# A change to a kernel

A Trainium2 kernel in raw Bass. Each change is traced through the code before it is run; then its result is given, and at the end why.

## The inputs

From the reference program:

~~~python
kernel_name = 'mk_vit_tower_d1_tok_img768_r4_be7ed4'
~~~

The reference program's inputs, by name, type and shape:

~~~text
x: float32 [64, 224, 224, 3]
L0_tok_W: float32 [768, 192]
L0_tok_b: float32 [192]
L0_attn_Wq: float32 [192, 192]
L0_attn_Wk: float32 [192, 192]
L0_attn_Wv: float32 [192, 192]
L0_attn_Wproj: float32 [192, 192]
L0_ffn_Wr: float32 [192, 8]
L0_ffn_w1: float32 [8, 192, 768]
L0_ffn_w3: float32 [8, 192, 768]
L0_ffn_w2: float32 [8, 768, 192]
L0_ffn_s1: float32 [192, 768]
L0_ffn_s3: float32 [192, 768]
L0_ffn_s2: float32 [768, 192]
~~~

## The kernel

This version passes the check below. Parts that the changes do not touch are left out, as marked.

~~~python
from contextlib import ExitStack
import numpy as np
import concourse.bass as bass
from concourse import mybir
ALU = mybir.AluOpType
ACT = mybir.ActivationFunctionType
AX = mybir.AxisListType
F32 = mybir.dt.float32
F16 = mybir.dt.float16
U32 = mybir.dt.uint32
I32 = mybir.dt.int32
B, GRID, PATCH = 64, 14, 16
S = GRID * GRID
N = B * S
D, NH, HD = 192, 12, 16
DP = PATCH * PATCH * 3
KP = DP // 128
TP = S // 2
UT = 4 * TP
UNITS = N // UT
PER = N // 128
# ... lines 22 to 29 stand in the diff
VW = HD + 1
SCORE_SCALE = float(np.sqrt(2.0)) / 4.0
QK_SCALE = 2.0 ** 5
QW = 64
# ... lines 34 to 40 stand in the diff
LAST = FAR - HELD
PACKED = LAST + S
MASKED = LAST + NEAR
# ... lines 44 to 47 left out
class Tally:
    def __init__(self):
        self.base, self.n = 0, 0
    def step(self, ins, sem):
        self.n += 1
        ins.then_inc(sem, 1)
# ... lines 54 to 58 left out
        self.base, self.n = self.start + j * per, 0
    def leave(self, trips):
        assert self.n == self.per, (self.n, self.per)
        self.base, self.n = self.start + trips * self.per, 0
# ... lines 63 to 73 left out
NB = 2
PAIRS = 2 * NH // 2
LAG = 4
# ... lines 77 to 86 stand in the diff
        return sum(1 for p in TURNS[kind] if p % NB == pos % NB and p < before)
    earlier = {"pro": (), "first": ("pro",), "mid": ("pro", "first"), "last": ("pro", "first"),
               "end": ("pro", "first", "last")}[kind]
# ... lines 90 to 109 left out
def image_rows(ap, u, b):
    rows = ap[bass.ds(u * UT, UT), :].rearrange("(i r) d -> r i d", r=S)
# ... lines 112 to 122 left out
def turn_near(nc, out, rows, ident):
    return nc.tensor.transpose(out, rows[:, 0:128], ident)
def turn_far(nc, out, rows, ident):
    nc.tensor.transpose(out, rows[:, D - 128:D], ident)
    return nc.tensor.transpose(out[0:D - 128], rows[:, 128:D], ident)
# ... lines 128 to 132 left out
def attention(nc, dram):
    with ExitStack() as ctx:
        def sb(name, shape, dt=F32):
            return ctx.enter_context(nc.sbuf_tensor(name, shape, dt))
        def sem(name):
            return ctx.enter_context(nc.semaphore(name))
        def ps(name):
            return ctx.enter_context(nc.psum_tensor(name, [128, 512], F32))
# ... lines 141 to 147 left out
        ident = sb("ident", [128, 128])
# ... lines 149 to 164 left out
        weights = sb("weights", [128, 4, 2, PACKED])
# ... lines 166 to 171 left out
        x2 = [sb(f"x2_{s}", [128, 4, D]) for s in range(2)]
# ... lines 173 to 196 left out
        constants = ((w_tok, "w_tok"), (bias, "bias"), (w_qkv, "w_qkv"), (w_proj, "w_proj"),
                     (w_route, "w_route"), (rope, "rope"), (ident, "ident"), (causal, "causal"))
        @block.sync
        def _(sp):
# ... lines 201 to 203 left out
            def turn(kind, u, prior, slot):
# ... lines 205 to 215 left out
                        sp.dma_start(image_rows(dram["x2"], u - 1, b), tile_rows(x2[prev], b)).then_inc(rows_out[prev], 16)
                if kind in ("pro", "first", "mid"):
# ... lines 218 to 223 left out
                    for b in range(2):
                        held = v_held[prev][HELD * b:HELD * b + HELD, :, b, :]
                        part = v[prev][0:HELD].rearrange("p (i b) h d -> p i b (h d)", b=2)[:, :, b, :]
# ... lines 227 to 332 left out
            def step(ins):
                chain.step(ins, vec)
# ... lines 335 to 484 left out
        def _(pool):
# ... lines 486 to 498 left out
            def turn(kind, u, prior, slot):
                pairs, has_next, has_prev = parts_of(kind)
                for n in range(PAIRS):
                    if pairs:
                        cross(u, n, kind == "first" and n == 0)
                    if n == 3 and has_next:
                        root(0, root_number(kind, u, 0))
                    if n == 5 and has_prev:
                        root(1, root_number(kind, u, 1))
            turns(pool, turn)
        @block.tensor
        def _(pe):
# ... lines 511 to 516 left out
            def turn(kind, u, prior, slot):
                prev = 1 - slot
                pairs, has_next, has_prev = parts_of(kind)
                def room(pos):
                    before = fills(kind, u, pos) - 1
# ... lines 522 to 538 left out
                def transpose_qk(g):
                    pos = QKT[g]
                    out = halfwords(room(pos))
                    for i in range(2):
                        for t, (to, rows) in enumerate(zip(TILE_AT, TILE_ROWS)):
                            at = (2 * g + i) * 2 * QW
                            src = qk[0:rows, t].rearrange("p a x -> p (a x)")[:, at:at + 2 * QW]
# ... lines 546 to 548 left out
                for n in range(PAIRS):
# ... lines 550 to 558 left out
                    if n < 4 and has_next:
                        if n == 0:
                            pe.wait_ge(patches_in[prev], 16 * (prior + 2) if kind == "mid" else 16)
                        pos, at = TOK[n // 2], n % 2 * D
# ... lines 563 to 613 left out
            def scores(kind, u, n, qk_t):
                image, at = n // (PAIRS // 2), 2 * (n % (PAIRS // 2))
                if kind != "first" or n >= 2:
                    pe.wait_ge(copied_out, PAIRS * u + n - 1)
                first = image * S
# ... lines 619 to 633 left out
            def attend(kind, u, n, v, held):
                image, at = n // (PAIRS // 2), 2 * (n % (PAIRS // 2))
# ... lines 636 to 639 left out
                for c, head in enumerate((at, at + 1)):
# ... lines 641 to 644 left out
                    nc.tensor.matmul(out[HELD:128, 0, head, :], w[:, LAST + HELD:MASKED], near, start=True, stop=True)
                    nc.tensor.matmul(out[0:HELD, 1, head, :], w[:, MASKED:MASKED + HELD], near, start=False, stop=True)
                    nc.tensor.matmul(out[HELD:FAR, 1, head, :], w[:, MASKED + HELD:PACKED], near, start=True, stop=False)
# ... lines 648 to 654 stand in the diff
        def sb(name, shape, dt=F32):
            return ctx.enter_context(nc.sbuf_tensor(name, shape, dt))
        def sem(name):
            return ctx.enter_context(nc.semaphore(name))
        full3 = [128, E, PER]
        probs, first, second, keep, key, scratch, running, carry = (
            sb(n, full3) for n in ("probs", "first_choice", "second_choice", "keep", "key", "scratch", "running", "carry"))
        top, norm, best, w1, w2 = (sb(n, [128, PER]) for n in ("top", "norm", "best", "w1", "w2"))
        before = sb("before", [128, 128])
# ... lines 664 to 670 stand in the diff
        reached = sb("reached", [128, TRIALS, 8 * CUT], F16)
        level = sb("level", [128, 2], I32)
        levels = sb("levels", [128, E, 2], I32)
# ... lines 674 to 677 left out
        offset = ctx.enter_context(nc.psum_tensor("offset", [128, 2, 512], F32))
        (logits_in, bits_in, consts_in, entry_in, shifted, powered, vec, keyed, keys_out, keys_in, compared, totalled,
         settled, level_out, levels_in, enlarged, ranked, summed, spacer) = map(sem, (
             "logits_in", "bits_in", "route_consts_in", "entry_in", "shifted", "powered", "route_steps", "keyed", "keys_out",
# ... lines 682 to 688 stand in the diff
            for dst, src in constants:
                sp.dma_start(dst[:], dram[src]).then_inc(consts_in, 16)
            sp.dma_start(bits[:], dram["bits"]).then_inc(bits_in, 16)
            sp.dma_start(entry[:], dram["entry"]).then_inc(entry_in, 16)
# ... lines 693 to 698 left out
            sp.dma_start(dram["level"], level[:]).then_inc(level_out, 16)
            sp.wait_ge(level_out, 16)
            each = dram["level"].rearrange("(e c) x -> c e x", c=CHUNKS)[0:1]
            sp.dma_start(levels[:], each.to_broadcast([128, E, 2])).then_inc(levels_in, 16)
            sp.wait_ge(T.raw_in, 48)
        @block.scalar
        def _(act):
            act.wait_ge(shifted, 1)
            nc.scalar.activation(probs[:], probs[:], ACT.Exp).then_inc(powered, 1)
            act.wait_ge(T.raw_in, 48)
            weights_hi(nc, T, 0)
        @block.gpsimd
        def _(pool):
            n = 0
            for w_lo in T.w_lo:
                for lo in w_lo[0:2]:
                    n += 1
                    nc.gpsimd.memset(lo[D - 128:128, INNER:2 * INNER], 0.0).then_inc(enlarged, 1)
                    pool.wait_ge(enlarged, n)
            pool.wait_ge(T.weights_hi, 3)
            for raw, hi, lo, last in lower_parts(T, 0):
                nc.gpsimd.tensor_scalar(raw, raw, WEIGHT_SCALE, None, ALU.mult).then_inc(enlarged, 1)
                pool.wait_ge(enlarged, n + 1)
                ins = nc.gpsimd.tensor_tensor(lo, raw, hi, ALU.subtract).then_inc(enlarged, 1)
                pool.wait_ge(enlarged, n + 2)
                n += 2
                if last:
                    pool.sem_inc(T.weights_lo, 1)
        @block.tensor
        def _(pe):
# ... lines 729 to 737 left out
            pe.wait_ge(compared, TRIALS * ROUNDS + 1)
            total_of(0)
# ... lines 740 to 746 stand in the diff
            def step(ins):
                chain.step(ins, vec)
                dve.wait_ge(vec, chain.value)
            def tt(out, a, b, op):
                step(nc.vector.tensor_tensor(out, a, b, op))
            def ts(out, a, s1, s2, op0, op1=None):
                step(nc.vector.tensor_scalar(out, a, s1, s2, op0, op1) if op1 is not None
                     else nc.vector.tensor_scalar(out, a, s1, None, op0))
# ... lines 755 to 770 left out
            def count_from(t, op, level):
                nc.vector.tensor_scalar(reached[:, t], by_expert[:], level.bitcast(F32), None, op).then_inc(compared, 1)
            def ranks(n, src):
                nc.vector.tensor_tensor_scan(flat(running), flat(carry), flat(src), 0.0, ALU.mult, ALU.add).then_inc(ranked, 1)
# ... lines 775 to 780 stand in the diff
            nc.vector.tensor_tensor(probs[:], probs[:], per_token(top), ALU.subtract).then_inc(shifted, 1)
            dve.wait_ge(powered, 1)
            fold(norm, probs, ALU.add)
            step(nc.vector.reciprocal(norm[:], norm[:]))
            tt(probs[:], probs[:], per_token(norm), ALU.mult)
            dve.wait_ge(consts_in, 16 * len(constants))
# ... lines 787 to 798 left out
            nc.vector.scalar_tensor_tensor(key[:], scratch[:], -1.0, key[:], ALU.add, ALU.add).then_inc(keyed, 1)
# ... lines 800 to 806 left out
            with dve.Fori(0, ROUNDS) as i:
# ... lines 808 to 815 left out
                dve.sem_inc(spacer, 1)
                for t in range(TRIALS):
                    step(nc.vector.copy_predicated(level[:, 0:1], enough[:, t:t + 1], trial[:, t:t + 1]))
                    if t < TRIALS - 1:
                        dve.sem_inc(spacer, 1)
# ... lines 821 to 831 left out
            tt(place[:], room, offset[:, 0, 0:E], ALU.subtract)
            tt(running[:], running[:], per_expert(place[:]), ALU.is_le)
# ... lines 834 to 840 stand in the diff
            for c, choice in enumerate((first, second)):
# ... lines 842 to 852 stand in the diff
    pass
def ffn_weights(ctx, nc):
    def sb(name, shape, dt=F32):
# ... lines 856 to 865 stand in the diff
def ffn_units(ctx, nc, T):
    def sb(name, shape, dt=F32):
        return ctx.enter_context(nc.sbuf_tensor(f"ffn_{name}", shape, dt))
    T.tokens_near_hi = sb("tokens_near_hi", [128, ST], F16)
    T.tokens_near_lo = sb("tokens_near_lo", [128, ST], F16)
    T.tokens_far = sb("tokens_far", [128, ST], F16)
    T.silu = sb("silu", [128, 2, ST])
    T.hidden = sb("hidden", [128, 2, ST])
    T.hidden_hi = [sb(f"hidden_hi{s}", [128, MI, ST], F16) for s in range(2)]
    T.hidden_lo = [sb(f"hidden_lo{s}", [128, MI, ST], F16) for s in range(2)]
    T.gate, T.up, T.out = (
        [ctx.enter_context(nc.psum_tensor(f"ffn_{name}{b}", [128, 512], F32)) for b in range(2)]
        for name in ("gate", "up", "out"))
    (T.gated, T.silued, T.multiplied, T.hi_ready, T.lo_ready, T.out_full, T.out_used, T.tokens_hi, T.tokens_lo) = (
        ctx.enter_context(nc.semaphore(n)) for n in (
            "gated", "silued", "multiplied", "hi_ready", "lo_ready", "out_full", "out_used", "tokens_hi", "tokens_lo"))
def load_weights(sp, dram, T, e):
    for dst, src in zip(T.raw, ("w1", "w3", "w2")):
# ... lines 884 to 890 stand in the diff
    for n, parts in enumerate(((near, far), (near, far), (whole,))):
        for part in parts:
            yield T.raw[n][part], T.w_hi[ws][n][part], T.w_lo[ws][n][part], part is parts[-1]
def weights_lo(nc, T, ws):
    for raw, hi, lo, last in lower_parts(T, ws):
        ins = nc.vector.scalar_tensor_tensor(lo, raw, WEIGHT_SCALE, hi, ALU.mult, ALU.subtract)
        if last:
            ins.then_inc(T.weights_lo, 1)
def tokens_hi(nc, T, near, far, n):
    nc.scalar.activation(T.tokens_near_hi[:, 0:n], near, ACT.Copy, scale=TOKEN_SCALE).then_inc(T.tokens_hi, 1)
    nc.scalar.activation(T.tokens_far[:, 0:n], far, ACT.Copy, scale=TOKEN_SCALE).then_inc(T.tokens_hi, 1)
def tokens_lo(nc, dve, T, g, near, far, n):
    dve.wait_ge(T.tokens_hi, 2 * g + 2)
    nc.vector.scalar_tensor_tensor(T.tokens_near_lo[:, 0:n], near, TOKEN_SCALE, T.tokens_near_hi[:, 0:n],
                                   ALU.mult, ALU.subtract).then_inc(T.tokens_lo, 1)
    nc.vector.scalar_tensor_tensor(T.tokens_far[D - 128:128, 0:n], far, TOKEN_SCALE, T.tokens_far[D - 128:128, 0:n],
                                   ALU.mult, ALU.subtract).then_inc(T.tokens_lo, 1)
def tensor_unit(nc, pe, T, g, ws, n):
    pe.wait_ge(T.tokens_lo, 2 * g + 6)
    for m in range(MI):
        pe.wait_ge(T.multiplied, MI * g + m + 1)
        near = slice(m * 128, (m + 1) * 128)
        far = slice(INNER + m * 128, INNER + (m + 1) * 128)
        for out, hi, lo in ((T.gate[m % 2], T.w_hi[ws][0], T.w_lo[ws][0]), (T.up[m % 2], T.w_hi[ws][1], T.w_lo[ws][1])):
            out = out[:, 0:n]
            near_hi, near_lo, far_both = T.tokens_near_hi[:, 0:n], T.tokens_near_lo[:, 0:n], T.tokens_far[:, 0:n]
            nc.tensor.matmul(out, hi[:, near], near_hi, start=True, stop=False)
            nc.tensor.matmul(out, hi[:, near], near_lo, start=False, stop=False)
            nc.tensor.matmul(out, lo[:, near], near_hi, start=False, stop=False)
            nc.tensor.matmul(out, hi[:, far], far_both, start=False, stop=False)
            last = nc.tensor.matmul(out, lo[:, far], far_both, start=False, stop=True)
# ... lines 922 to 928 stand in the diff
        for c, (at, rows) in enumerate(tiles[n * per:(n + 1) * per]):
            out = T.out[n][0:rows, c * D:(c + 1) * D]
            for m in range(MI):
                hi, lo = T.hidden_hi[slot][:, m, at:at + rows], T.hidden_lo[slot][:, m, at:at + rows]
                nc.tensor.matmul(out, hi, w_hi[:, m, :], start=(m == 0), stop=False)
                nc.tensor.matmul(out, hi, w_lo[:, m, :], start=False, stop=False)
                last = nc.tensor.matmul(out, lo, w_hi[:, m, :], start=False, stop=(m == MI - 1))
        last.then_inc(T.out_full, 1)
def scalar_unit(nc, act, T, g, slot, n):
    def hi(m):
        act.wait_ge(T.multiplied, MI * g + m + 3)
        nc.scalar.copy(T.hidden_hi[slot][:, m, 0:n], T.hidden[:, m % 2, 0:n]).then_inc(T.hi_ready, 1)
    for m in range(MI):
        act.wait_ge(T.gated, MI * g + m + 1)
        act.wait_ge(T.multiplied, MI * g + m + 1)
        nc.scalar.activation(T.silu[:, m % 2, 0:n], T.gate[m % 2][:, 0:n], ACT.Silu,
                             scale=1.0 / (TOKEN_SCALE * WEIGHT_SCALE)).then_inc(T.silued, 1)
# ... lines 946 to 952 stand in the diff
                                ALU.subtract).then_inc(T.lo_ready, 1)
    for m in range(MI):
        dve.wait_ge(T.silued, MI * g + m + 1)
        dve.wait_ge(T.lo_ready, MI * g + m + 1)
        nc.vector.scalar_tensor_tensor(T.hidden[:, m % 2, 0:n], T.up[m % 2][:, 0:n],
                                       HIDDEN_SCALE / (TOKEN_SCALE * WEIGHT_SCALE), T.silu[:, m % 2, 0:n],
# ... lines 959 to 992 stand in the diff
        def sem(name):
            return ctx.enter_context(nc.semaphore(name))
        ffn_units(ctx, nc, T)
        x_t = [sb(f"x_t{s}", [128, 2, ST]) for s in range(2)]
        base = [sb(f"base{s}", [128, 4, D]) for s in range(2)]
        sums = [sb(f"sums{s}", [128, 4, D]) for s in range(2)]
        rows = [sb(f"tokens{s}", [128, 4, D]) for s in range(2)]
        done = [sb(f"done{s}", [128, 4, D]) for s in range(2)]
        ids = [sb(f"ids{s}", [128, 4, 2], U32) for s in range(2)]
        kept = [sb(f"kept{s}", [128, 4, 2], U32) for s in range(2)]
        ident = sb("ident2", [128, 128])
        turned = [ctx.enter_context(nc.psum_tensor(f"turned{k}", [128, 512], F32)) for k in range(2)]
# ... lines 1005 to 1019 stand in the diff
                sp.dma_start(x_t[slot][:, :, 0:n], columns(dram["x2_t"], g * ST, n)).then_inc(xt_in[slot], 16)
                sp.wait_ge(T.out_used, 2 * g)
                sp.sem_inc(load_spacer, 1)
                sp.dma_start(base[slot][:, 0:len(tiles), :], shared_rows(dram["h2"], g, tiles))\
                  .then_inc(base_in[slot], 16)
# ... lines 1025 to 1052 stand in the diff
            for t in range(PER):
                for c in range(2):
                    n = 2 * t + c
                    if t:
                        pool.wait_ge(dispatched[c], 16 * t)
                        pool.sem_inc(spacer, 1)
                    nc.gpsimd.indirect_dma_start(
                        out=dram["table"][:, :],
                        out_offset=bass.IndirectOffsetOnAxis(ap=slot_of[:, n:n + 1], axis=0),
# ... lines 1062 to 1101 stand in the diff
            pool.sem_inc(spacer, 1)
            scatter(XUNITS - 1, 1)
            pool.wait_ge(scattered[1], 64 * XUNITS // 2)
        @block.tensor
        def _(pe):
# ... lines 1107 to 1138 stand in the diff
                act.wait_ge(T.out_used, 2 * g + 4)
                act.dma_start(shared_rows(dram["out"], g, tiles), sums[slot][:, 0:len(tiles), :])\
                   .then_inc(sums_out[slot], 16)
            def split_shared(half, slot, n):
                act.wait_ge(xt_in[slot], 16 * half + 16)
                tokens_hi(nc, T, x_t[slot][:, 0, 0:n], x_t[slot][:, 1, 0:n], n)
# ... lines 1145 to 1164 stand in the diff
                elif isinstance(g, int) and g == SHARED - 2:
                    split_shared(half + 1, 0, TAIL)
                else:
# ... lines 1168 to 1191 stand in the diff
        def _(dve):
            for primed in (T.multiplied, T.lo_ready, T.out_used):
                dve.sem_inc(primed, 2)
# ... lines 1195 to 1200 stand in the diff
                tokens_lo(nc, dve, T, SHARED + v, turned[0][:, 0:XU], turned[1][D - 128:128, 0:XU], XU)
            def add(g, half, slot, tiles):
                dve.wait_ge(base_in[slot], 16 * half + 16)
                dve.wait_ge(sums_out[slot], 16 * half + 16)
                per = len(tiles) // 2
                for n in range(2):
                    dve.wait_ge(T.out_full, 2 * g + n + 1)
                    nc.vector.scalar_tensor_tensor(
                        sums[slot][:, per * n:per * n + per, :],
                        T.out[n][:, 0:per * D].rearrange("p (t d) -> p t d", t=per),
# ... lines 1211 to 1218 stand in the diff
                    split_shared(g + 1, 0, TAIL)
                else:
# ... lines 1221 to 1249 stand in the diff
    angle = np.arange(2 * NEAR, dtype=np.float32)[:, None] * freq.astype(np.float32)[None, :]
    table = np.stack([np.cos(angle), np.sin(angle)], 1).astype(np.float32) * np.float32(QK_SCALE)
    return np.ascontiguousarray(table.reshape(2, NEAR, 2, half).transpose(1, 0, 2, 3).reshape(NEAR, -1))
def causal_mask():
    last = np.arange(128)[:, None] <= HELD + np.arange(LAST)[None, :]
# ... lines 1255 to 1263 left out
def layout(x, L0_tok_W, L0_tok_b, L0_attn_Wq, L0_attn_Wk, L0_attn_Wv, L0_attn_Wproj, L0_ffn_Wr, L0_ffn_w1, L0_ffn_w3,
# ... lines 1265 to 1267 left out
    entry = np.zeros((128, PER, 2, 2), np.uint32)
    entry[..., 0] = np.arange(N).reshape(128, PER)[:, :, None]
# ... lines 1270 to 1272 left out
    return {
# ... lines 1274 to 1281 left out
        "causal": causal_mask(),
        "before": np.triu(np.ones((128, 128), np.float32), 1),
        "same": np.kron(np.eye(E, dtype=np.float32), np.ones((128 // E, 128 // E), np.float32)),
# ... lines 1285 to 1291 stand in the diff
        "w2": np.concatenate([inner_rows(w) for w in (*L0_ffn_w2, L0_ffn_s2)]),
    }
def kernel(**inputs):
    import concourse.bacc as _bacc
    from concourse.bass_utils import run_bass_kernel_spmd as _run
    arrays = layout(**{k: np.asarray(v) for k, v in inputs.items()})
    nc = _bacc.Bacc("TRN2", target_bir_lowering=False, num_devices=1)
    dram = {n: nc.dram_tensor("in_" + n, a.shape, mybir.dt.from_np(a.dtype), kind="ExternalInput").ap()
# ... lines 1300 to 1306 stand in the diff
    r = _run(nc, [{"in_" + n: a for n, a in arrays.items()}], core_ids=[0])
    return r.results[0]["out_rows"][:N].reshape(B, S, D)
~~~

## The check

Each version is built for the chip and then run in the instruction-level simulator with its race detector on. The run must end, and the outputs must be finite and agree with the reference within bounds. A version can fail by a data race, a semaphore race, a deadlock, NaN or inf, wrong values, a read of memory that it has not written, or a refusal by the build. The simulator fills memory that was never written with NaN and refuses most reads of bytes that still belong to an earlier tile.

## Change 1, to the kernel above

~~~diff
--- before.py
+++ after.py
@@ -22,8 +22,6 @@
 E, INNER = 8, 768
 MI = INNER // 128
 CAP = -(-N * 2 * 5 // (E * 4))
-SLOTS = E * CAP
-EU = CAP // UT
 KD = D // 2
 HALF = UNITS // 2
 EPS = 1e-5
@@ -34,7 +32,7 @@
 QR = 3 * HD + 1
 GUARD = 2.0 ** -14
 FLOOR = 3 * 2.0 ** -24
-assert CAP % UT == 0 and UNITS % 2 == 0
+assert UNITS % 2 == 0
 NEAR = 128
 FAR = S - NEAR
 HELD = 64
@@ -77,10 +75,9 @@
 ST = 512
 SHARED = -(-N // ST)
 TAIL = N - (SHARED - 1) * ST
-XT = 126
-XR = CAP // 8 - 3 * XT
-XU = 3 * XT + XR
-XUNITS = E * CAP // XU
+XU = 512
+XUNITS = (2 * N + E * (XU - 1)) // XU
+SLOTS = XUNITS * XU
 SPARE = XU
 def fills(kind, u, pos):
     def jobs(kind, before=99):
@@ -648,7 +645,7 @@
                     last = nc.tensor.matmul(out[HELD:FAR, 1, head, :], w[0:FAR, 0:LAST], far, start=False, stop=True)
                 last.then_inc(attended, 1)
             turns(pe, turn)
-def routing(nc, dram, slot_of, entry, T):
+def routing(nc, dram, slot_of, entry, weights_of, T):
     ROUNDS, TRIALS, CHUNKS = 15, 3, 128 // E
     CUT = N // CHUNKS // 8
     with ExitStack() as ctx:
@@ -664,7 +661,14 @@
         same = sb("same", [128, 128])
         same16 = sb("same16", [128, 128], F16)
         rank = sb("rank", [128, E])
-        base = sb("base", [128, E])
+        ones = sb("ones", [128, 128])
+        row = sb("row", [128, 1])
+        numbers = sb("numbers", [128, XUNITS])
+        ended = sb("ended", [128, XUNITS, E])
+        owner = sb("owner", [128, XUNITS])
+        rounded = sb("rounded", [128, E], I32)
+        units = sb("units", [128, E])
+        ends = sb("ends", [128, E])
         place = sb("place", [128, E])
         bits = sb("bits", [128, ROUNDS * TRIALS], I32)
         by_expert = sb("by_expert", [128, 8 * CUT])
@@ -682,7 +686,7 @@
              "keys_in", "compared", "totalled", "settled", "level_out", "levels_in", "enlarged", "ranked", "prefix_summed",
              "route_spacer"))
         block = ctx.enter_context(nc.Block())
-        constants = ((rank, "rank"), (same, "same"), (before, "before"), (base, "base"))
+        constants = ((rank, "rank"), (same, "same"), (before, "before"), (row, "row"), (numbers, "numbers"))
         @block.sync
         def _(sp):
             sp.dma_start(probs[:], dram["logits"].rearrange("e (p t) -> p e t", p=128)).then_inc(logits_in, 16)
@@ -740,7 +744,10 @@
             pe.wait_ge(consts_in, 16 * len(constants))
             for n in range(2):
                 pe.wait_ge(ranked, n + 1)
-                nc.tensor.matmul(offset[:, n, 0:E], before[:], running[:, :, PER - 1], start=True, stop=True).then_inc(summed, 1)
+                last = nc.tensor.matmul(offset[:, n, 0:E], before[:], running[:, :, PER - 1], start=True, stop=True)
+                if n:
+                    last = nc.tensor.matmul(offset[:, n, E:2 * E], ones[:], running[:, :, PER - 1], start=True, stop=True)
+                last.then_inc(summed, 1)
         @block.vector
         def _(dve):
             chain = Tally()
@@ -775,6 +782,7 @@
                 dve.wait_ge(summed, n + 1)
             step(nc.vector.memset(carry[:], 1.0))
             step(nc.vector.memset(carry[:, :, 0], 0.0))
+            step(nc.vector.memset(ones[:], 1.0))
             step(nc.vector.memset(level[:], 0))
             dve.wait_ge(logits_in, 16)
             fold(top, probs, ALU.max)
@@ -834,7 +842,13 @@
             tt(running[:], running[:], key[:], ALU.mult)
             tt(keep[:], running[:], scratch[:], ALU.add)
             ranks(1, keep)
-            tt(place[:], base[:], offset[:, 1, 0:E], ALU.add)
+            ts(rounded[:], offset[:, 1, E:2 * E], float(XU - 1), None, ALU.add)
+            ts(rounded[:], rounded[:], XU.bit_length() - 1, None, ALU.logical_shift_right)
+            step(nc.vector.tensor_copy(units[:], rounded[:]))
+            step(nc.vector.tensor_tensor_scan(ends[:], ones[:, 0:E], units[:], 0.0, ALU.mult, ALU.add))
+            tt(units[:], ends[:], units[:], ALU.subtract)
+            ts(units[:], units[:], float(XU), float(-SLOTS - 1), ALU.mult, ALU.add)
+            tt(place[:], units[:], offset[:, 1, 0:E], ALU.add)
             tt(running[:], running[:], per_expert(place[:]), ALU.add)
             tt(running[:], running[:], keep[:], ALU.mult)
             slots = slot_of[:].rearrange("p (t c) -> p t c", c=2)
@@ -842,11 +856,15 @@
                 tt(choice[:], choice[:], running[:], ALU.mult)
                 fold(best, choice, ALU.add)
                 ts(slots[:, :, c], best[:], float(SLOTS), None, ALU.add)
+            tt(ended[:], numbers[:].unsqueeze(2).to_broadcast([128, XUNITS, E]),
+               ends[:].unsqueeze(1).to_broadcast([128, XUNITS, E]), ALU.is_ge)
+            step(nc.vector.tensor_reduce(owner[:], ended[:], AX.X, ALU.add))
+            ts(owner[:], owner[:], float(E - 1), None, ALU.min)
+            ts(weights_of[:], owner[:], 128.0, row[:, 0:1], ALU.mult, ALU.add)
 TOKEN_SCALE, WEIGHT_SCALE, HIDDEN_SCALE = 2.0 ** 6, 2.0 ** 6, 2.0 ** 4
 WHOLE = tuple((t * 128, 128) for t in range(ST // 128))
 SHORT = tuple((t * 128, 128) for t in range(TAIL // 128))
-ROUTED = tuple((t * XT, XT) for t in range(3)) + ((3 * XT, XR),)
-assert TAIL == 256 and SHARED % 2 == 1 and XUNITS == 8 * E and ROUTED[-1][0] + XR == XU
+assert TAIL == 256 and SHARED % 2 == 1 and XUNITS % 2 == 0 and XU == ST
 def columns_of(tiles):
     return tiles[-1][0] + tiles[-1][1]
 class FfnTensors:
@@ -856,10 +874,12 @@
         return ctx.enter_context(nc.sbuf_tensor(f"ffn_{name}", shape, dt))
     T = FfnTensors()
     T.raw = [sb(f"raw{n}", [128, 2 * INNER]) for n in (1, 3)] + [sb("raw2", [128, MI * D])]
-    T.w_hi = [[sb(f"w{n}_hi{s}", [128, 2 * INNER], F16) for n in (1, 3)] + [sb(f"w2_hi{s}", [128, MI * D], F16)]
-              for s in range(2)]
-    T.w_lo = [[sb(f"w{n}_lo{s}", [128, 2 * INNER], F16) for n in (1, 3)] + [sb(f"w2_lo{s}", [128, MI * D], F16)]
-              for s in range(2)]
+    T.front = [sb(f"front{s}", [128, 8 * INNER], F16) for s in range(2)]
+    T.back = [sb(f"back{s}", [128, 2 * MI * D], F16) for s in range(2)]
+    parts = [[t[:, k * 2 * INNER:(k + 1) * 2 * INNER] for k in range(4)] for t in T.front]
+    backs = [[t[:, k * MI * D:(k + 1) * MI * D] for k in range(2)] for t in T.back]
+    T.w_hi = [[parts[s][0], parts[s][2], backs[s][0]] for s in range(2)]
+    T.w_lo = [[parts[s][1], parts[s][3], backs[s][1]] for s in range(2)]
     T.raw_in, T.weights_hi, T.weights_lo = (
         ctx.enter_context(nc.semaphore(n)) for n in ("raw_in", "weights_hi", "weights_lo"))
     return T
@@ -884,7 +904,7 @@
         sp.dma_start(dst[:], dram[src][bass.ds(e * 128, 128), :]).then_inc(T.raw_in, 16)
 def weights_hi(nc, T, ws):
     for raw, hi in zip(T.raw, T.w_hi[ws]):
-        nc.scalar.activation(hi[:], raw[:], ACT.Copy, scale=WEIGHT_SCALE).then_inc(T.weights_hi, 1)
+        nc.scalar.activation(hi, raw[:], ACT.Copy, scale=WEIGHT_SCALE).then_inc(T.weights_hi, 1)
 def lower_parts(T, ws):
     near, far = (slice(0, 128), slice(0, INNER)), (slice(0, D - 128), slice(INNER, 2 * INNER))
     whole = (slice(0, 128), slice(0, MI * D))
@@ -922,7 +942,7 @@
         last.then_inc(T.gated, 1)
 def tensor_out(nc, pe, T, g, slot, ws, tiles):
     pe.wait_ge(T.lo_ready, MI * g + MI + 2)
-    w_hi, w_lo = (w[ws][2][:].rearrange("p (m n) -> p m n", m=MI) for w in (T.w_hi, T.w_lo))
+    w_hi, w_lo = (w[ws][2].rearrange("p (m n) -> p m n", m=MI) for w in (T.w_hi, T.w_lo))
     per = len(tiles) // 2
     for n in range(2):
         pe.wait_ge(T.out_used, 2 * g + n + 1)
@@ -946,7 +966,7 @@
         if m:
             hi(m - 1)
     hi(MI - 1)
-def vector_unit(nc, dve, T, g, slot, n):
+def vector_unit(nc, dve, T, g, slot, n, between=None):
     def lo(m):
         dve.wait_ge(T.hi_ready, MI * g + m + 1)
         nc.vector.tensor_tensor(T.hidden_lo[slot][:, m, 0:n], T.hidden[:, m % 2, 0:n], T.hidden_hi[slot][:, m, 0:n],
@@ -959,34 +979,30 @@
                                        ALU.mult, ALU.mult).then_inc(T.multiplied, 1)
         if m:
             lo(m - 1)
+        if m == 2 and between:
+            between()
     lo(MI - 1)
 def shared_units(eng, unit):
     unit(0, 0, 0, WHOLE)
-    with eng.Fori(0, (SHARED - 3) // 2) as j:
+    with eng.Fori(0, E) as j:
+        unit(2 * j + 1, j, 1, WHOLE, j)
+        unit(2 * j + 2, j + 1, 0, WHOLE, j)
+    with eng.Fori(E, (SHARED - 3) // 2) as j:
         unit(2 * j + 1, j, 1, WHOLE)
         unit(2 * j + 2, j + 1, 0, WHOLE)
     unit(SHARED - 2, (SHARED - 3) // 2, 1, WHOLE)
     unit(SHARED - 1, (SHARED - 1) // 2, 0, SHORT)
 def expert_units(eng, unit):
-    def expert(e, ws):
-        for i in (0, 1):
-            unit(e, ws, 8 * e + i, 4 * e, i)
-        with eng.Fori(1, 3) as j:
-            unit(e, ws, 8 * e + 2 * j, 4 * e + j, 2)
-            unit(e, ws, 8 * e + 2 * j + 1, 4 * e + j, 3)
-        for i in (6, 7):
-            unit(e, ws, 8 * e + i, 4 * e + 3, i)
-    for i in range(8):
-        unit(0, 1, i, i // 2, i)
-    with eng.Fori(0, (E - 2) // 2) as pair:
-        expert(2 * pair + 1, 0)
-        expert(2 * pair + 2, 1)
-    expert(E - 1, 0)
-def opening(e, i):
-    return isinstance(e, int) and e == 0 and i == 0
-def closing(e, i, last):
-    return isinstance(e, int) and e == E - 1 and i >= last
-def ffn(nc, dram, T, slot_of, entry):
+    unit(0, 0, 0)
+    unit(1, 0, 1)
+    with eng.Fori(1, XUNITS // 2 - 1) as j:
+        unit(2 * j, j, 0)
+        unit(2 * j + 1, j, 1)
+    unit(XUNITS - 2, XUNITS // 2 - 1, 0)
+    unit(XUNITS - 1, XUNITS // 2 - 1, 1)
+def among(v, first):
+    return isinstance(v, int) and v >= first
+def ffn(nc, dram, T, slot_of, entry, weights_of):
     with ExitStack() as ctx:
         def sb(name, shape, dt=F32):
             return ctx.enter_context(nc.sbuf_tensor(name, shape, dt))
@@ -1005,15 +1021,18 @@
         xt_in, base_in, sums_out, dispatched, ids_in, rows_in, scattered = (
             [sem(f"{n}{s}") for s in range(2)] for n in (
                 "xt_in", "base_in", "sums_out", "dispatched", "ids_in", "rows_in", "scattered"))
-        ident_in, turned_full, ids_kept, spacer, load_spacer = map(sem, (
-            "ident_in", "turned_full", "ids_kept", "pool_spacer", "load_spacer"))
+        front_in, back_in = ([sem(f"{n}{s}") for s in range(2)] for n in ("front_in", "back_in"))
+        ident_in, turned_full, ids_kept, spacer, load_spacer, staged = map(sem, (
+            "ident_in", "turned_full", "ids_kept", "pool_spacer", "load_spacer", "staged"))
+        owner_set = sem("owner_set")
+        owner = [sb(f"owner{s}", [128, 1], U32) for s in range(2)]
         block = ctx.enter_context(nc.Block())
         def shared_rows(ap, g, tiles):
             return ap[bass.ds(g * ST, columns_of(tiles)), :].rearrange("(t p) d -> p t d", p=128)
         @block.sync
         def _(sp):
             sp.dma_start(ident[:], dram["ident"]).then_inc(ident_in, 16)
-            def unit(g, half, slot, tiles):
+            def unit(g, half, slot, tiles, e=None):
                 n = columns_of(tiles)
                 sp.wait_ge(T.tokens_lo, 2 * g + 2)
                 sp.sem_inc(load_spacer, 1)
@@ -1025,28 +1044,27 @@
                 if isinstance(g, int) and g == 0:
                     sp.wait_ge(T.weights_lo, 3)
                     load_weights(sp, dram, T, 0)
+                if e is not None and slot == 0:
+                    sp.wait_ge(T.weights_lo, 3 * e + 6)
+                    sp.sem_inc(load_spacer, 1)
+                    sp.dma_start(dram["front"][bass.ds(e * 128, 128), :], T.front[1][:]).then_inc(staged, 16)
+                    sp.dma_start(dram["back"][bass.ds(e * 128, 128), :], T.back[1][:]).then_inc(staged, 16)
+                    load_weights(sp, dram, T, e + 1)
             shared_units(sp, unit)
             def load_ids(v, slot):
-                for at, width in ((0, 3), (3, 1)):
-                    part = dram["table"][bass.ds(v * XU + at * XT, width * (XT if at == 0 else XR)), :]
-                    height = XT if at == 0 else XR
-                    sp.dma_start(ids[slot][0:height, at:at + width, :], part.rearrange("(p t) c -> p t c", t=width))\
-                      .then_inc(ids_in[slot], 16)
+                part = dram["table"][bass.ds(v * XU, XU), :]
+                sp.dma_start(ids[slot][:], part.rearrange("(p t) c -> p t c", p=128)).then_inc(ids_in[slot], 16)
             for s in range(2):
                 sp.wait_ge(dispatched[s], 16 * PER)
             for s in range(2):
                 load_ids(s, s)
-            def routed(e, ws, v, half, i):
-                if i == 0 and not closing(e, i, 0):
-                    sp.wait_ge(T.weights_lo, 3 * e + 6)
-                    sp.sem_inc(load_spacer, 1)
-                    load_weights(sp, dram, T, e + 1)
-                if not closing(e, i, 6):
-                    sp.wait_ge(rows_in[i % 2], 64 * half + 64)
+            def routed(v, half, slot):
+                if not among(v, XUNITS - 2):
+                    sp.wait_ge(rows_in[slot], 64 * half + 64)
                     sp.sem_inc(load_spacer, 1)
                     sp.wait_ge(ids_kept, v + 1)
                     sp.sem_inc(load_spacer, 1)
-                    load_ids(v + 2, i % 2)
+                    load_ids(v + 2, slot)
             expert_units(sp, routed)
         @block.gpsimd
         def _(pool):
@@ -1062,40 +1080,61 @@
                         in_=entry[:, 2 * n:2 * n + 2], in_offset=None, bounds_check=SLOTS - 1, oob_is_err=False)\
                       .then_inc(dispatched[c], 16)
             def gather(v, half, slot):
-                pool.wait_ge(ids_in[slot], 32 * half + 32)
+                pool.wait_ge(ids_in[slot], 16 * half + 16)
                 pool.sem_inc(spacer, 1)
-                for t, (_, height) in enumerate(ROUTED):
+                for t in range(4):
                     nc.gpsimd.indirect_dma_start(
-                        out=rows[slot][0:height, t, :], out_offset=None, in_=dram["x2"][:, :],
-                        in_offset=bass.IndirectOffsetOnAxis(ap=ids[slot][0:height, t, 0:1], axis=0),
+                        out=rows[slot][:, t, :], out_offset=None, in_=dram["x2"][:, :],
+                        in_offset=bass.IndirectOffsetOnAxis(ap=ids[slot][:, t, 0:1], axis=0),
                         bounds_check=N + SPARE - 1, oob_is_err=False).then_inc(rows_in[slot], 16)
+            def owned(v, slot):
+                nc.gpsimd.tensor_copy(owner[slot][:], weights_of[:, bass.ds(v, 1)]).then_inc(owner_set, 1)
+                pool.wait_ge(owner_set, v + 1)
+                pool.sem_inc(spacer, 1)
+            def weights(slot, src, dst, landed):
+                nc.gpsimd.indirect_dma_start(
+                    out=dst[:], out_offset=None, in_=dram[src][:, :],
+                    in_offset=bass.IndirectOffsetOnAxis(ap=owner[slot][:], axis=0),
+                    bounds_check=E * 128 - 1, oob_is_err=False).then_inc(landed, 16)
             def scatter(v, slot):
                 pool.wait_ge(T.out_used, 2 * (SHARED + v) + 4)
                 pool.sem_inc(spacer, 1)
-                for t, (_, height) in enumerate(ROUTED):
+                for t in range(4):
                     nc.gpsimd.indirect_dma_start(
                         out=dram["out"][:, :],
-                        out_offset=bass.IndirectOffsetOnAxis(ap=kept[slot][0:height, t, 0:1], axis=0),
-                        in_=done[slot][0:height, t, :], in_offset=None, bounds_check=N + SPARE - 1, oob_is_err=True,
+                        out_offset=bass.IndirectOffsetOnAxis(ap=kept[slot][:, t, 0:1], axis=0),
+                        in_=done[slot][:, t, :], in_offset=None, bounds_check=N + SPARE - 1, oob_is_err=True,
                         compute_op=ALU.add).then_inc(scattered[slot], 16)
+            pool.wait_ge(staged, 32 * E + 32)
+            pool.sem_inc(spacer, 1)
+            owned(0, 1)
+            weights(1, "front", T.front[1], front_in[1])
+            weights(1, "back", T.back[1], back_in[1])
             for s in range(2):
                 gather(s, 0, s)
-            def routed(e, ws, v, half, i):
-                slot = i % 2
-                if not (opening(e, 0) and i < 2):
+            def routed(v, half, slot):
+                if not among(v, XUNITS - 1):
+                    pool.wait_ge(T.gated, MI * (SHARED + v))
+                    pool.sem_inc(spacer, 1)
+                    owned(v + 1, slot)
+                    weights(slot, "front", T.front[slot], front_in[slot])
+                if not (isinstance(v, int) and v < 2):
                     pool.wait_ge(scattered[slot], 64 * half)
                     pool.sem_inc(spacer, 1)
-                nc.gpsimd.tensor_copy(kept[slot][0:XT, 0:3], ids[slot][0:XT, 0:3])
-                nc.gpsimd.tensor_copy(kept[slot][0:XR, 3], ids[slot][0:XR, 3]).then_inc(ids_kept, 1)
-                if not closing(e, i, 6):
+                nc.gpsimd.tensor_copy(kept[slot][:], ids[slot][:]).then_inc(ids_kept, 1)
+                if not among(v, XUNITS - 2):
                     pool.wait_ge(turned_full, v + 1)
                     pool.sem_inc(spacer, 1)
                     gather(v + 2, half + 1, slot)
-                if opening(e, 0) and i == 1:
+                if not among(v, XUNITS - 1):
+                    pool.wait_ge(T.out_full, 2 * (SHARED + v))
+                    pool.sem_inc(spacer, 1)
+                    weights(slot, "back", T.back[slot], back_in[slot])
+                if isinstance(v, int) and v == 1:
                     for s in range(2):
                         pool.wait_ge(sums_out[s], 16 * (SHARED // 2 + 2 - s))
                         pool.sem_inc(spacer, 1)
-                if not opening(e, i):
+                if not (isinstance(v, int) and v == 0):
                     scatter(v - 1, 1 - slot)
             expert_units(pool, routed)
             pool.wait_ge(scattered[0], 64 * XUNITS // 2)
@@ -1107,32 +1146,33 @@
             pe.wait_ge(ident_in, 16)
             def turn(v, half, slot):
                 pe.wait_ge(rows_in[slot], 64 * half + 64)
-                for t, (at, height) in enumerate(ROUTED):
-                    src = rows[slot][0:height, t, :]
-                    eye = ident[0:height, 0:height]
-                    turn_near(nc, turned[0][:, at:at + height], src, eye)
-                    last = turn_far(nc, turned[1][:, at:at + height], src, eye)
+                for t, (at, height) in enumerate(WHOLE):
+                    src = rows[slot][:, t, :]
+                    turn_near(nc, turned[0][:, at:at + height], src, ident[:])
+                    last = turn_far(nc, turned[1][:, at:at + height], src, ident[:])
                 last.then_inc(turned_full, 1)
-            def unit(g, half, slot, tiles):
+            def unit(g, half, slot, tiles, e=None):
                 tensor_unit(nc, pe, T, g, 0, columns_of(tiles))
                 if tiles is SHORT:
                     turn(0, 0, 0)
                 if not (isinstance(g, int) and g == 0):
                     tensor_out(nc, pe, T, g - 1, 1 - slot, 0, WHOLE)
             shared_units(pe, unit)
-            def routed(e, ws, v, half, i):
+            def back_of(v, half, slot):
+                pe.wait_ge(back_in[1 - slot], 16 * half + 16)
+                tensor_out(nc, pe, T, SHARED + v, 1 - slot, 1 - slot, WHOLE)
+            def routed(v, half, slot):
                 g = SHARED + v
-                if i == 0:
-                    pe.wait_ge(T.weights_lo, 3 * e + 6)
-                tensor_unit(nc, pe, T, g, ws, XU)
-                if not closing(e, i, 7):
-                    turn(v + 1, half + i % 2, 1 - i % 2)
-                if opening(e, i):
+                pe.wait_ge(front_in[1 - slot], 16 * half + 16)
+                tensor_unit(nc, pe, T, g, 1 - slot, XU)
+                if not among(v, XUNITS - 1):
+                    turn(v + 1, half + slot, 1 - slot)
+                if isinstance(v, int) and v == 0:
                     tensor_out(nc, pe, T, g - 1, 0, 0, SHORT)
                 else:
-                    tensor_out(nc, pe, T, g - 1, i % 2, 1 - ws if i == 0 else ws, ROUTED)
+                    back_of(v - 1, half - (1 - slot), 1 - slot)
             expert_units(pe, routed)
-            tensor_out(nc, pe, T, SHARED + XUNITS - 1, 0, 0, ROUTED)
+            back_of(XUNITS - 1, XUNITS // 2 - 1, 1)
         @block.scalar
         def _(act):
             def store(g, slot, tiles):
@@ -1145,20 +1185,20 @@
             def split(v):
                 act.wait_ge(turned_full, v + 1)
                 tokens_hi(nc, T, turned[0][:, 0:XU], turned[1][:, 0:XU], XU)
-            def put(v, half, slot, first):
-                if not first:
+            def put(v, half, slot):
+                if not (isinstance(v, int) and v < 2):
                     act.wait_ge(scattered[slot], 64 * half)
                 act.wait_ge(ids_kept, v + 1)
                 g = SHARED + v
                 for n in range(2):
                     act.wait_ge(T.out_full, 2 * g + n + 1)
-                    for c, (_, height) in enumerate(ROUTED[2 * n:2 * n + 2]):
+                    for c in range(2):
                         t = 2 * n + c
-                        last = nc.scalar.activation(done[slot][0:height, t, :], T.out[n][0:height, c * D:(c + 1) * D],
-                                                    ACT.Copy, scale=kept[slot][0:height, t, 1:2].bitcast(F32))
+                        last = nc.scalar.activation(done[slot][:, t, :], T.out[n][:, c * D:(c + 1) * D],
+                                                    ACT.Copy, scale=kept[slot][:, t, 1:2].bitcast(F32))
                     last.then_inc(T.out_used, 1)
             split_shared(0, 0, ST)
-            def unit(g, half, slot, tiles):
+            def unit(g, half, slot, tiles, e=None):
                 scalar_unit(nc, act, T, g, slot, columns_of(tiles))
                 if tiles is SHORT:
                     split(0)
@@ -1168,24 +1208,21 @@
                     split_shared(half + slot, 1 - slot, ST)
                 if not (isinstance(g, int) and g == 0):
                     store(g - 1, 1 - slot, WHOLE)
-                if isinstance(g, int) and g == SHARED - 2:
-                    act.wait_ge(T.raw_in, 96)
+                if e is not None and slot == 1:
+                    act.wait_ge(staged, 32 * e + 32)
+                    act.wait_ge(T.raw_in, 48 * e + 96)
                     weights_hi(nc, T, 1)
             shared_units(act, unit)
-            def routed(e, ws, v, half, i):
-                g = SHARED + v
-                scalar_unit(nc, act, T, g, 1 - i % 2, XU)
-                if not closing(e, i, 7):
+            def routed(v, half, slot):
+                scalar_unit(nc, act, T, SHARED + v, 1 - slot, XU)
+                if not among(v, XUNITS - 1):
                     split(v + 1)
-                if i == 1 and not closing(e, i, 0):
-                    act.wait_ge(T.raw_in, 48 * e + 144)
-                    weights_hi(nc, T, 1 - ws)
-                if opening(e, i):
-                    store(g - 1, 0, SHORT)
+                if isinstance(v, int) and v == 0:
+                    store(SHARED - 1, 0, SHORT)
                 else:
-                    put(v - 1, half - (1 - i % 2), 1 - i % 2, opening(e, 0) and i in (1, 2))
+                    put(v - 1, half - (1 - slot), 1 - slot)
             expert_units(act, routed)
-            put(XUNITS - 1, XUNITS // 2 - 1, 1, False)
+            put(XUNITS - 1, XUNITS // 2 - 1, 1)
             for s in range(2):
                 act.wait_ge(sums_out[s], 16 * (SHARED // 2 + 2 - s))
         @block.vector
@@ -1195,6 +1232,7 @@
             dve.sem_inc(T.tokens_lo, 4)
             for s in range(2):
                 dve.sem_inc(sums_out[s], 16)
+            dve.sem_inc(staged, 32)
             def split_shared(g, slot, n):
                 tokens_lo(nc, dve, T, g, x_t[slot][:, 0, 0:n], x_t[slot][D - 128:128, 1, 0:n], n)
             def split(v):
@@ -1211,8 +1249,11 @@
                         1.0 / (HIDDEN_SCALE * WEIGHT_SCALE), base[slot][:, per * n:per * n + per, :],
                         ALU.mult, ALU.add).then_inc(T.out_used, 1)
             split_shared(0, 0, ST)
-            def unit(g, half, slot, tiles):
-                vector_unit(nc, dve, T, g, slot, columns_of(tiles))
+            def unit(g, half, slot, tiles, e=None):
+                def remainders():
+                    dve.wait_ge(T.weights_hi, 3 * e + 6)
+                    weights_lo(nc, T, 1)
+                vector_unit(nc, dve, T, g, slot, columns_of(tiles), remainders if e is not None and slot == 0 else None)
                 if tiles is SHORT:
                     split(0)
                 elif isinstance(g, int) and g == SHARED - 2:
@@ -1221,29 +1262,24 @@
                     split_shared(g + 1, 1 - slot, ST)
                 if not (isinstance(g, int) and g == 0):
                     add(g - 1, half - (1 - slot), 1 - slot, WHOLE)
-                if isinstance(g, int) and g == SHARED - 2:
-                    dve.wait_ge(T.weights_hi, 6)
-                    weights_lo(nc, T, 1)
             shared_units(dve, unit)
-            def routed(e, ws, v, half, i):
+            def routed(v, half, slot):
                 g = SHARED + v
-                vector_unit(nc, dve, T, g, 1 - i % 2, XU)
-                if not closing(e, i, 7):
+                vector_unit(nc, dve, T, g, 1 - slot, XU)
+                if not among(v, XUNITS - 1):
                     split(v + 1)
-                if i == 1 and not closing(e, i, 0):
-                    dve.wait_ge(T.weights_hi, 3 * e + 9)
-                    weights_lo(nc, T, 1 - ws)
-                if opening(e, i):
+                if isinstance(v, int) and v == 0:
                     add(g - 1, SHARED // 2, 0, SHORT)
             expert_units(dve, routed)
 def build(nc, dram):
     with (nc.sbuf_tensor("slot_of", [128, PER * 2], U32) as slot_of,
-          nc.sbuf_tensor("entry", [128, PER * 2 * 2], U32) as entry):
+          nc.sbuf_tensor("entry", [128, PER * 2 * 2], U32) as entry,
+          nc.sbuf_tensor("weights_of", [128, XUNITS], U32) as weights_of):
         attention(nc, dram)
         with ExitStack() as ctx:
             T = ffn_weights(ctx, nc)
-            routing(nc, dram, slot_of, entry, T)
-            ffn(nc, dram, T, slot_of, entry)
+            routing(nc, dram, slot_of, entry, weights_of, T)
+            ffn(nc, dram, T, slot_of, entry, weights_of)
 def rope_table():
     half = HD // 2
     freq = (np.float32(1.0) / np.power(np.float32(10000.0), np.arange(half, dtype=np.float32) / np.float32(half)))
@@ -1285,7 +1321,8 @@
         "rank": np.tile(np.arange(E, 0, -1, dtype=np.float32), (128, 1)),
         "entry": entry.reshape(128, -1),
         "empty_table": empty.reshape(XUNITS + 2, -1),
-        "base": np.tile(np.arange(E, dtype=np.float32) * CAP - SLOTS - 1, (128, 1)),
+        "row": np.arange(128, dtype=np.float32)[:, None],
+        "numbers": np.tile(np.arange(XUNITS, dtype=np.float32), (128, 1)),
         "bits": np.tile((np.arange(1, 4)[None, :] << np.arange(28, -1, -2)[:, None]).reshape(-1), (128, 1)).astype(np.int32),
         "w1": np.concatenate([near_far(w) for w in (*L0_ffn_w1, L0_ffn_s1)]),
         "w3": np.concatenate([near_far(w) for w in (*L0_ffn_w3, L0_ffn_s3)]),
@@ -1300,7 +1337,7 @@
             for n, a in arrays.items()}
     for n, shape, dt in (("h2", (N, D), F32), ("x2", (N + SPARE, D), F32), ("x2_t", (2 * 128, N), F32),
                          ("table", ((XUNITS + 2) * XU, 2), U32), ("logits", (E, N), F32), ("keys", (E, N), F32),
-                         ("level", (128, 2), I32)):
+                         ("level", (128, 2), I32), ("front", (E * 128, 8 * INNER), F16), ("back", (E * 128, 2 * MI * D), F16)):
         dram[n] = nc.dram_tensor("dram_" + n, shape, dt, kind="Internal").ap()
     dram["out"] = nc.dram_tensor("out_rows", (N + SPARE, D), F32, kind="ExternalOutput").ap()
     build(nc, dram)
~~~

### Trace

1. The diff in order.
   - Constants: XU=512, `XUNITS`, `SLOTS`; `CAP % UT` assertion dropped.
   - Routing: `ones`, `row`, `numbers`, `ended`, `owner`, `rounded`, `units`, `ends`; a second matmul into `offset[:, 1, E:2*E]`; `place` from prefix sums; `weights_of` written.
   - Weights: `T.front`, `T.back` with slices as `w_hi`, `w_lo`.
   - `vector_unit`: `between` hook. `shared_units`: `e` for the first 8 pairs. `expert_units`: flat over 56 units.
   - ffn: `front_in`, `back_in`, `staged`, `owner_set`, `owner[2]`; SP stages slot 1 to DRAM; Pool gathers weights; PE, ACT and DVE re-indexed.
   - Host: `row`, `numbers`, DRAM `front` and `back`.

2. Sizes. N=12544, CAP=3920. (25088+8·511)/512 gives XUNITS=56, even, SLOTS=28672. The sum of ceil(n_e/512) is at most floor(29176/512)=56, so every kept token has a slot. SHARED=25, TAIL=256. The weight tiles keep their size (4·3072+2·2304 bytes per slot), and the routing additions are about 3 KiB.

3. Is `ones` ready for PE? Its memset is a waited `step` before `ranked` rises, and PE waits `ranked`. The second matmul has `start=True` in the same bank as `offset[:, 1, 0:E]`. The Trainium skill's page "PSUM — Partial Sum Buffer" says that clears bits, not data, and nothing accumulates there. `summed` rises on the later matmul, and PE completes in order.

4. Slot arithmetic. Count+511 goes to int32, shifts right by 9, becomes float, and is scanned to inclusive `ends`. `ends-units` times 512, minus SLOTS+1, plus the prefix and the 1-based rank, plus SLOTS gives the zero-based slot. A dropped choice yields SLOTS, beyond `SLOTS - 1`, so it is skipped. `owner` counts `numbers >= ends` and is capped at 7; `weights_of` peaks at 7·128+127=1023, the bound. `tensor_tensor` with `offset` takes one PSUM input. All constants are behind `consts_in` of 80.

5. Expert preparation. Is slot 1 overwritten while being staged?
   - e=0: ACT waits `staged` 32 (primed by DVE) and `raw_in` 96, then raises `weights_hi` to 6. DVE at m=2 of unit 2 waits 6 and raises `weights_lo` to 6. SP waits 6, stages two DMAs to `staged` 64, and reloads raw.
   - e=1: ACT waits 64 and `raw_in` 144, all full counts.
   - e=7: `weights_lo` 27, `staged` reaches 288.
   
   Pool waits 32·8+32=288. Zeros in rows 64–127 of `lo` come from the four memsets and travel with the stage. Every slot 1 overwrite is behind `staged`.

6. Does DVE's hook deadlock? ACT produces `weights_hi` 3e+6 at the end of unit 2e+1, before the silu of unit 2e+2 that DVE already consumed at m=2. SP's wait for `weights_lo` in unit 2e+2 holds back the x_t load of 2e+3, which DVE needs after that unit. It moves on. Units run 1–16, then 17–22 for j=8..10, then 23 and 24.

7. The last `load_weights(8)` reads rows 1024–1151, which exist (eight experts and the shared one). Nothing waits for `raw_in` 480 afterwards, but nobody touches raw later, so no access conflicts.

8. Weight gathers. Unit v uses weight slot 1-v%2. `routed(0)` waits `gated` 150, so shared unit 24 has finished front[0]. `routed(1)` waits 156, so unit 0 has finished front[1]. `back` waits `out_full` 50 at v=0, covering unit 24, and 2·(25+v) in general, covering unit v-1. PE at v=2j waits `front_in[1]` 16j+16 and `back_in[0]` 16j; at v=2j+1 `front_in[0]` 16j+16 and `back_in[1]` 16j+16. The supplies match, and each semaphore has one DMA in flight. At the end, `back_of(55, 27, 1)` waits `back_in[0]` 448, the 28th load.

9. Order across engines at v=20: PE needs front(20) from Pool's trip 19, rows(21) from trip 19, back(19) from trip 18. Pool's `out_full` wait needs PE's output of 19, which is therefore supplied. ACT `put(19)` needs scatter(17), issued in trip 18. No cycle appears. At v=2, `put` gets a register index and waits for `scattered[1] >= 0`, harmless.

10. Does `owned(v + 1, slot)` overwrite an offset still in use? At `routed(1)`, `owner[1]` is rewritten; its readers were front(0) and back(0), both issued in the prologue. `gated` 156 implies front(0) landed. No wait on `back_in[1]` precedes it: PE's `back_of(0)` follows tensor_unit of unit 1. What carries the order is that the offset read belongs to a gather issued by Pool, and the copy is a later Pool instruction. Per "DMA: Bandwidth & Descriptors", Q7 cores compute SWDGE descriptors before an engine moves bytes, so the offset should be consumed at generation. Whether the detector holds that read until DMA completion is not stated. "GPSIMD Engine Reference" warns that consecutive Pool instructions are no barrier between cores, so this close is weaker; a turn of matmuls lies between in time.

11. The copy itself: `owner_set` is waited for v+1 before the gather reads it, counts 1, 2, ..., 56. Good.

12. Token gather and scatter. `ids` now takes 512 rows as `(p t)`, one DMA of 16; the gather waits 16·half+16. SP reloads after `rows_in` and `ids_kept`. `kept[slot]` waits for scatter(v-2), and this also orders accumulates: scatter(v-1) is issued after scatter(v-2) landed, so a token in two experts' neighbouring units loses nothing. Final count 64·28=1792 is met. Padding rows come from left-out `empty` lines, sized by names of this file.

13. PSUM reuse: `turn(v+1)` follows tensor_unit(v), which waited for `tokens_lo` of v. `put` reads `T.out` after `out_full` and raises `out_used`, so the next write is ordered.

14. Forecast: arithmetic, counts and cycles close. The riskiest new access is the overwrite of `owner[slot]` after the back gather's offset read. It rests on Pool order for the offset read and is the one place where a data race could be reported. A pass is the likelier result.

Verdict before the run: it passes the check (chance of passing: 66 in 100).

### Result

The version failed with a data race.

~~~text
RaceCondition: Single-core race (core 0)
WRITE(owner0) without proper synchronization with prior op READ(owner0) that updates back_in0 to 16, but this WRITE only waited on back_in0 >= 0.
Prior Instruction I-5797 :  PL DMACopy out=[dt.float16@ffn_back0_set:[[2304, 128], [1, 2304]]] in=[dt.float16@dram_back_set:[[2304, 1024], [1, 2304]], dt.uint32@owner0_set:[[1, 128], [1, 1]], R[Pool_val_1023_5795]] queue=qPoolDynamic mode=Copy oob_is_err=False cce_op=AluOpType.bypass single_packet=False ant_dge_precooked=False  update:S[back_in0]+=16
Current Instruction I-5859 :  PL TensorCopy out=[dt.uint32@owner0_set:[[1, 128], [1, 1]]] in=[dt.uint32@weights_of_set:R[Pool_tmp_5864][[56, 128], [1, 1]]]  update:S[owner_set]++1
~~~

## Trying a fix

Step 10 found it. The write is the copy in `owned(v + 1, slot)` at `v` = 2 onto `owner0`; the read is trip 0's back gather, completing at `back_in0` 16. Pool needs `back_in[slot]` at `16 * half + 16 * slot`, slot 1 counting its prologue gather; `gated` covers the front one.

~~~diff
--- before.py
+++ after.py
@@ -1117,4 +1117,6 @@
                     pool.wait_ge(T.gated, MI * (SHARED + v))
                     pool.sem_inc(spacer, 1)
+                    pool.wait_ge(back_in[slot], 16 * half + 16 * slot)
+                    pool.sem_inc(spacer, 1)
                     owned(v + 1, slot)
                     weights(slot, "front", T.front[slot], front_in[slot])
~~~

Before trip 2 rewrites `owner[0]` the wait asks for 16, before trip 3 rewrites `owner[1]` for 32: every back gather issued so far on that slot. Those gathers were issued at least one trip earlier, so no cycle arises, and the next increment follows the wait on Pool. The remaining risk is a second fault hidden behind this one, such as in the left-out padding or zeroing lines, which makes a pass likely but not certain. Chance of passing: 77 in 100.

The patched version passed the check.

The run confirms that the `back_in[slot]` wait closes the race and that no other fault appears in this check; the patched version was not run on a chip. It cures the fault by real order, for both `owner` tiles. It gives up a possible overlap in trip 2: the front gather for unit 3 now waits until the back gather for unit 1 has landed. The padding and zeroing lines named in the forecast were a guess at left-out code.

## Why change 1 failed

The deciding rule comes from the message: a gather's read of its offset tile counts as open until the waits order it, and the count that the message names is the one that the gather's DMA raises on completion. Before the change no `owner` tile existed: SP loaded each expert's weights by plain DMA at a computed row.

Harm on a chip is unclear. Q7 cores generate the SWDGE descriptors, and the run does not show when they last read the offset tile; trip 1's `owner_set` wait of 3 also lies between.

The trace in hindsight. Step 10 found the right kind of hazard and the missing `back_in` wait, on `owner[1]`, then closed with "the offset should be consumed at generation". That was assumed: the step admitted that the detector's rule was not stated. Its cited warning about consecutive Pool instructions spoke against the close, and "a turn of matmuls lies between in time" does not by itself order the back gather's read before the rewrite.

The kernel's code gave a hint: `ids` is another offset tile, and `load_ids(v + 2, slot)` is held until `rows_in[slot]` is full. The back offset had no such wait before `owned`.

Step 10 also traced only `owner[1]` at v=1, while the reported pair is on `owner0`. Why the checker named this and not the v=1 pair is not shown. That pair also lacks a `back_in[1]` wait, and the patched version supplies it. It may be ordered another way: in trip 0 Pool waits for `turned_full` 1, which PE raises after the token gather that Pool issued behind back(0). Step 14 ranked the risk correctly but forecast a pass.

To carry over. When an indirect DMA's offset tile is reused, find what orders the rewrite after every DMA that reads it, here both front and back. A wait for the DMA's full completion count does so, on the writing engine, or on an engine that it waits for if that engine passes it before the increment that the writer waits for, as PE's `front_in` wait does through `gated`. Issue on the same Pool queue alone does not satisfy the checker.
